# A change to a kernel

A Trainium2 kernel in raw Bass. Each change is traced through the code before it is run; then its result is given, and at the end why.

## The inputs

From the reference program:

~~~python
kernel_name = 'mk_xattn_ffn_d1_seqx_r2_272f84'
~~~

The reference program's inputs, by name, type and shape:

~~~text
x: float32 [2, 1024, 2048]
ctx_4096: float32 [2, 2048, 2048]
L0_xattn_x1_scale: float32 [1]
L0_xattn_x1_zp: float32 [1]
L0_xattn_x2_scale: float32 [1]
L0_xattn_x2_zp: float32 [1]
L0_ffn_W_base: float32 [2048, 2048]
L0_ffn_b_base: float32 [2048]
L0_ffn_W_router: float32 [8, 2048]
L0_ffn_lora_A: float32 [8, 16, 2048]
L0_ffn_lora_B: float32 [8, 2048, 16]
~~~

## The kernel

This version passes the check below. Parts that the changes do not touch are left out, as marked.

~~~python
import concourse.bass as bass
from concourse import mybir
from contextlib import ExitStack
FP32 = mybir.dt.float32
FP16 = mybir.dt.float16
I32 = mybir.dt.int32
ALU = mybir.AluOpType
ACT = mybir.ActivationFunctionType
AX = mybir.AxisListType
P = 128
BATCH = 2
TOKENS = 1024
D = 2048
KT = D // P
JT = D // P
CH = 512
NC = TOKENS // CH
# ... lines 18 to 23 stand in the diff
SCALING = 2.0
HALF = KT // 2
LN_STEPS = 6
EXPONENT = 0x7F800000
def xattn_ffn(nc, x, xT, ctx, s1, z1, s2, z2, w_t, w_n, bias, ar_a, ar_r, b_t, outT):
    es = ExitStack()
    with es:
        base = (nc.sbuf_base + 31) // 32 * 32
        at = {"top": base}
        def take(name, nbytes):
            at[name] = at["top"]
            at["top"] += (nbytes + 31) // 32 * 32
            return at[name]
        def place(name, shape, dtype, offset):
            return nc.alloc_sbuf_tensor_at(name, shape, dtype, offset=offset)
        def small(name, shape, dtype=FP32):
            n = 1
            for d in shape[1:]:
                n *= d
# ... lines 43 to 53 stand in the diff
        rows_n = [2, 1]
        rows, norm, q1n = [], [], []
        for b in range(BATCH):
# ... lines 57 to 59 left out
            norm.append([place(f"norm{b}_{s}", [P, D], FP32, o + (n + s) * D * 4) for s in range(n)])
            q1n.append([place(f"q1n{b}_{s}", [P, D], FP16, o + 2 * n * D * 4 + s * D * 2) for s in range(n)])
        ctx_f = [place(f"ctx_f{s}", [P, HALF, P], FP32, C + s * HALF * P * 4) for s in range(4)]
# ... lines 63 to 71 stand in the diff
        hwT = place("hwT", [P, BATCH * TOKENS], FP32, C)
        shiftB = place("shiftB", [P, BATCH * TOKENS], FP32, C + BATCH * TOKENS * 4)
        rstdB = place("rstdB", [P, BATCH * TOKENS], FP32, CR)
        meanB = place("meanB", [P, BATCH * TOKENS], FP32, ACC)
# ... lines 76 to 82 stand in the diff
        ones16 = small("ones16", [P, P], FP16)
        onesF = small("onesF", [P, P])
        b_f = [small(f"b_f{s}", [P, P]) for s in range(2)]
        stats = [small(f"stats{s}", [P, 4, 6]) for s in range(2)]
# ... lines 87 to 96 stand in the diff
        spread = small("spread", [P, P])
        colt = small("colt", [P, 2])
        lower = small("lower", [P, E, E])
# ... lines 100 to 106 left out
        def pc(i):
            return par[:, i:i + 1]
        S1, Z1, S2, Z2 = pc(0), pc(1), pc(2), pc(3)
# ... lines 110 to 116 stand in the diff
        bank = [es.enter_context(nc.psum_tensor(f"bank{i}", [P, CH], FP32)) for i in range(8)]
        scratch = nc.dram_tensor("scratch", [8, P], FP32, kind="Internal").ap()
        def sem(name):
            return es.enter_context(nc.semaphore(name))
# ... lines 121 to 126 left out
        ln_norm = sem("ln_norm")
        ln_affine = sem("ln_affine")
        ln_round = sem("ln_round")
# ... lines 130 to 135 left out
        bound_in = sem("bound_in")
# ... lines 137 to 146 left out
        x2_done = sem("x2_done")
        hi_done = sem("hi_done")
        lo_done = sem("lo_done")
        acc_zero = sem("acc_zero")
        acc_step = sem("acc_step")
        acc_done = sem("acc_done")
        stat_ready = sem("stat_ready")
        ar_landed = sem("ar_landed")
        ar_max = sem("ar_max")
        ar_scaled = sem("ar_scaled")
        ar_hi = sem("ar_hi")
        ar_lo = sem("ar_lo")
        asum_ready = sem("asum_ready")
        h_ready = sem("h_ready")
        nat_step = sem("nat_step")
# ... lines 162 to 164 left out
        hw_ready = sem("hw_ready")
        hw_step = sem("hw_step")
# ... lines 167 to 177 stand in the diff
        w_summed = sem("w_summed")
        w_step = sem("w_step")
# ... lines 180 to 186 left out
        g_ready = sem("g_ready")
        g_taken = sem("g_taken")
        u_step = sem("u_step")
# ... lines 190 to 200 stand in the diff
            def settle():
# ... lines 202 to 208 stand in the diff
                if before is not None:
                    sp.wait_ge(ctx_round, before)
                settle()
                sp.dma_start(ctx_f[slot][:, :, :],
                             ctx[b, bass.ds(j, 1), :, hh * HALF:(hh + 1) * HALF, :].rearrange("a p k n -> (a p) k n")
                             ).then_inc(ctx_landed[slot], 16)
            def load_x2(b, j, c, slot, before):
                if before is not None:
                    sp.wait_ge(lo_done, before)
                    sp.wait_ge(acc_done, before)
                settle()
                sp.dma_start(x2[slot][:, :], xT[bass.ds(j * P, P), b * TOKENS + c * CH:b * TOKENS + (c + 1) * CH]
                             ).then_inc(x2_landed[slot], 16)
            for s in range(2):
                load_rows(s, 0, s, None)
            for k in range(4):
                load_ctx(0, k // 2, k % 2, k, None)
# ... lines 226 to 248 stand in the diff
                sp.dma_start(ar_f[:, :, E * R:AR], ar_r).then_inc(ar_landed, 16)
            def load_w(j, before):
                for s in range(2):
                    if before is not None:
                        sp.wait_ge(w_summed, 2 * before - 1 + s)
# ... lines 254 to 275 left out
            def second(i, last):
                for jj in range(2):
                    j = 2 * i + jj
                    if not (last and jj == 1):
                        load_w(j + 1, j + 1)
                    for c in range(4):
                        store(j, 4 * j + c, c)
                    if not last:
                        load_b(j + 2, jj, 4 * j + 4)
# ... lines 285 to 287 left out
            for c in range(4):
                sp.wait_ge(stored[c], 16 * JT)
        @block.scalar
# ... lines 291 to 302 stand in the diff
                    A.activation(q1T[b][:, h * HALF:(h + 1) * HALF, bass.ds(t * P, P)],
                                 bank[4 + h][:, :].bitcast(FP16).rearrange("p (k t) -> p k t", t=P),
                                 ACT.Copy).then_inc(q1T_copied, 1)
# ... lines 306 to 308 left out
            def y_out(n, g, k):
                if k % 2 == 0:
                    act.wait_ge(col_ready, g + 1)
                    A.activation(colt[:, k // 2:k // 2 + 1], bank[6 + k // 2][:, CH - 1:CH], ACT.Copy, scale=ND1S).then_inc(col_taken, 1)
                    act.wait_ge(col_taken, g + 1)
                act.wait_ge(y_ready, n + 1)
                A.activation(bank[k][:, :], bank[k][:, :], ACT.Identity, bias=colt[:, k // 2:k // 2 + 1], scale=S12).then_inc(y_affine, 1)
            def hi_out(n, b, j, c, k):
# ... lines 317 to 345 stand in the diff
                y_out(n0 + 3, 2 * gi + 1, 3)
                hi_out(n0 + 2, b, 2 * i + 1, 0, 2)
                hi_out(n0 + 3, b, 2 * i + 1, 1, 3)
                if not last:
                    for k in range(2, 4):
                        ctx_affine_of(k, 4 * gi + 4 + k, gi + 2)
            with act.Fori(0, JT // 2) as i:
                first(i, 0, i, False)
# ... lines 354 to 361 stand in the diff
                    act.wait_ge(w_step, 4 * j + 1 + s)
                    A.activation(w_r[s][:, :], w_r[s][:, :], ACT.Copy, accum_out=wst[:, s, 1:2]).then_inc(w_summed, 1)
            def w_high(j, slot):
                act.wait_ge(w_scaled, j + 1)
                for s in range(2):
                    act.wait_ge(wf_landed[s], 16 * (j + 1))
                    A.activation(w_p[slot][0][:, s * HALF:(s + 1) * HALF, :], w_f[s][:, :, :], ACT.Copy,
                                 scale=wst[:, slot, 4:5]).then_inc(w_hi, 1)
            w_sums(0)
            w_high(0, 0)
            for b in range(BATCH):
                act.wait_ge(nat_step, 4 * b + 3)
# ... lines 374 to 389 stand in the diff
                for jj in range(2):
                    j = 2 * i + jj + 1
                    w_sums(j + 1)
                    act.wait_ge(g_ready, 4 * j)
                    w_high(j + 1, jj)
# ... lines 395 to 401 stand in the diff
            V.memset(colt[:, :], 0.0)
            V.reciprocal(IS1, S1)
# ... lines 404 to 430 left out
            V.tensor_scalar(DDS, T2, S12, float(D), ALU.mult, ALU.mult).then_inc(par_step, 1)
            dve.wait_ge(par_step, 5)
            V.tensor_scalar(T0, T0, S12, float(D), ALU.mult, ALU.mult).then_inc(par_step, 1)
# ... lines 434 to 439 stand in the diff
                for q in range(4):
# ... lines 441 to 447 stand in the diff
                V.tensor_scalar(lnt[:, s, 0:1], mv[s][:, 1:2], EPS, None, ALU.add).then_inc(ln_step, 1)
            def ln_body(T, b, s):
                dve.wait_ge(ln_std, T + 1)
                V.reciprocal(lnt[:, s, 1:2], std1[:, bass.ds(T, 1)]).then_inc(ln_step, 1)
                dve.wait_ge(ln_step, LN_STEPS * T + 4)
                V.tensor_scalar(lnt[:, s, 2:3], lnt[:, s, 1:2], lnt[:, s, 1:2], lnt[:, s, 0:1], ALU.mult, ALU.mult).then_inc(ln_step, 1)
# ... lines 454 to 463 stand in the diff
                    dve.wait_ge(q1_turned, turned)
# ... lines 465 to 477 stand in the diff
                V.scalar_tensor_tensor(bnd[:, :], m, -1.0, m, ALU.mult, ALU.max).then_inc(bound_step, 1)
                dve.wait_ge(bound_step, v + 1)
                V.scalar_tensor_tensor(bnd[:, :], std1[:, b * TT:(b + 1) * TT], SQRT_D, bnd[:, :], ALU.mult, ALU.add).then_inc(bound_step, 1)
                dve.wait_ge(bound_step, v + 2)
                V.tensor_reduce(red[:, 0:1], bnd[:, :], AX.X, ALU.max).then_inc(bound_step, 1)
# ... lines 483 to 494 left out
            def ctx_round_of(k, h, free):
# ... lines 496 to 498 left out
                dst = ctx_q[k // 2][:, (k % 2) * HALF:(k % 2 + 1) * HALF, :]
# ... lines 500 to 502 left out
            def x2_of(n, k, landed):
                dve.wait_ge(x2_landed[k], landed)
                dve.wait_ge(y_affine, n + 1)
                V.tensor_tensor(x2[k][:, :], bank[k][:, :], x2[k][:, :], ALU.add).then_inc(x2_done, 1)
            def lo_of(n, b, j, c, k):
                dve.wait_ge(hi_done, n + 1)
                V.scalar_tensor_tensor(x2p[b][:, bass.ds(j, 1), 1, c * CH:(c + 1) * CH].rearrange("p a t -> p (a t)"),
# ... lines 510 to 527 stand in the diff
                    ln_head(TT + i, 1, 0, 16 * (TT // 2 + 1) + 16 * i)
                x2_of(n0, 0, 16 * (gi + 1))
# ... lines 530 to 533 left out
                if b == 0:
                    ln_tail(TT + i, 1, 0, 2 * (TT + i))
# ... lines 536 to 545 stand in the diff
                lo_of(n0 + 3, b, 2 * i + 1, 1, 3)
            with dve.Fori(0, JT // 2) as i:
                first(i, 0, i, False)
            bound(1)
# ... lines 550 to 572 stand in the diff
                    V.tensor_reduce(wst[:, s, 0:1], w_r[s][:, :], AX.X, ALU.max, apply_absolute_value=True).then_inc(w_step, 1)
                dve.wait_ge(w_step, 4 * j + 2)
# ... lines 575 to 590 left out
            def w_low(j, slot):
                for s in range(2):
                    dve.wait_ge(w_hi, 2 * j + s + 1)
                    V.scalar_tensor_tensor(w_p[slot][1][:, s * HALF:(s + 1) * HALF, :].rearrange("p k o -> p (k o)"),
                                           w_f[s][:, :, :].rearrange("p k o -> p (k o)"), wst[:, slot, 4:5],
                                           w_p[slot][0][:, s * HALF:(s + 1) * HALF, :].rearrange("p k o -> p (k o)"),
                                           ALU.mult, ALU.subtract).then_inc(w_lo, 1)
            w_bound_of(0, 0)
            w_scale_of(0, 0)
            w_low(0, 0)
# ... lines 601 to 614 stand in the diff
                V.tensor_tensor(nv[:, VE, g], nv[:, VE, g], nv[:, RS, g], ALU.subtract).then_inc(nat_step, 1)
                dve.wait_ge(nat_std, b + 1)
                V.reciprocal(nv[:, RS, g], nv[:, STD, g]).then_inc(nat_step, 1)
                dve.wait_ge(nat_step, v + 5)
# ... lines 619 to 625 left out
                V.tensor_tensor(nv[:, RS, g], nv[:, MR, g], nv[:, RS, g], ALU.mult).then_inc(route_step, 1)
                dve.wait_ge(route_step, w + 4)
                V.tensor_scalar(nv[:, RSX, g], nv[:, RS, g], xs[:, b, 1:2], None, ALU.mult)
                V.tensor_tensor(nv[:, MR, g], nv[:, RS, g], nv[:, MEAN, g], ALU.mult)
                V.tensor_scalar(nv[:, SH, g], nat[:, 0, g], ND2S, DDS, ALU.mult, ALU.add)
# ... lines 631 to 644 stand in the diff
                                           nv[:, NSM, b * TT + t:b * TT + t + 1], h[:, E * R:AR], ALU.mult, ALU.add)
                V.memset(red[:, 0:1], 0.0).then_inc(route_step, 1)
# ... lines 647 to 673 left out
                V.tensor_scalar(tile1[:, 1, :], tile1[:, 1, :], asc[:, 1:2], SCALING, ALU.mult, ALU.mult).then_inc(hw_step, 1)
                dve.wait_ge(hw_step, 2 * b + 1)
                V.tensor_tensor(ex[:, :, :], ex[:, :, :], tile1[:, 1, :].unsqueeze(2).to_broadcast([P, TT, E]), ALU.mult).then_inc(hw_step, 1)
                dve.wait_ge(hw_step, 2 * b + 2)
# ... lines 678 to 707 stand in the diff
                V.scalar_tensor_tensor(u[c][:, :], meanB[:, t], wst[:, slot, 6:7], u[c][:, :], ALU.mult, ALU.add).then_inc(u_step, 1)
                dve.wait_ge(u_step, 3 * n + 1)
                V.scalar_tensor_tensor(u[c][:, :], shiftB[:, t], bias_s[:, bass.ds(j, 1)], u[c][:, :], ALU.add, ALU.add).then_inc(u_step, 1)
                dve.wait_ge(u_step, 3 * n + 2)
                V.scalar_tensor_tensor(u[c][:, :], src[:, :, 1, :].rearrange("p a t -> p (a t)"), xs[:, b, 1:2], u[c][:, :], ALU.mult, ALU.add).then_inc(u_step, 1)
                dve.wait_ge(u_step, 3 * n + 3)
                V.scalar_tensor_tensor(u[c][:, :], src[:, :, 0, :].rearrange("p a t -> p (a t)"), xs[:, b, 1:2], u[c][:, :], ALU.mult, ALU.add).then_inc(u_ready, 1)
            def n_mod(c):
                return c % 2
# ... lines 717 to 731 stand in the diff
                    second_j(2 * i + 1 + jj, 1 - jj, True, False)
            second_j(JT - 1, 1, False, False)
        @block.gpsimd
        def _(pool):
            G = nc.gpsimd
# ... lines 737 to 744 left out
            def roundtrip(src, done, value, row, out_sem, in_sem, count):
                pool.wait_ge(done, value)
# ... lines 747 to 772 stand in the diff
        def _(pe):
            M = nc.tensor
            pe.wait_ge(par_step, 8)
            def turn(T, b, t, s):
                pe.wait_ge(q1_ready, T + 1)
                for h in range(2):
                    if not (isinstance(T, int) and T == 0):
                        pe.wait_ge(q1T_copied, 2 * T - 1 + h)
                    dst = bank[4 + h][:, :].bitcast(FP16)
                    for k in range(HALF):
                        kk = h * HALF + k
                        ins = M.transpose(dst[:, k * P:(k + 1) * P], q1n[b][s][:, kk * P:(kk + 1) * P], ident16[:, :])
                    ins.then_inc(q1_turned, 1)
            def row_sums(b):
                for t in range(TT):
                    g = b * TT + t
                    for k in range(KT):
                        ins = M.matmul(bank[7][:, g:g + 1], q1T[b][:, k, t * P:(t + 1) * P], ones16[:, 0:1], start=(k == 0), stop=(k == KT - 1))
# ... lines 791 to 797 left out
            def product(b, g, k0, taken):
                slot = k0 // 2
# ... lines 800 to 802 left out
                for k in range(KT):
                    ins = M.matmul(bank[6 + slot][:, CH - 1:CH], ctx_q[slot][:, k, :], ones16[:, 0:1], start=(k == 0), stop=(k == KT - 1))
                ins.then_inc(col_ready, 1)
                for c in range(NC):
                    if taken:
                        pe.wait_ge(x2_done, 2 * g + c - 3)
                    for k in range(KT):
                        ins = M.matmul(bank[k0 + c][:, :], ctx_q[slot][:, k, :], q1T[b][:, k, c * CH:(c + 1) * CH],
# ... lines 811 to 819 left out
            pe.wait_ge(q1T_copied, 4 * TT)
            pe.wait_ge(col_taken, JT)
# ... lines 822 to 873 stand in the diff
                    for k in range(KT):
                        for q, (wh, xh) in enumerate(((0, 0), (0, 1), (1, 0))):
                            M.matmul(dst, w_p[slot][wh][:, k, :], x2p[b][:, k, xh, t], start=(k == 0 and q == 0), stop=False)
                    M.matmul(dst, b_f[slot][:, :], hwT[:, c * CH:(c + 1) * CH], start=False, stop=True).then_inc(g_ready, 1)
# ... lines 878 to 914 left out
~~~

## The check

Each version is built for the chip and then run in the instruction-level simulator with its race detector on. The run must end, and the outputs must be finite and agree with the reference within bounds. A version can fail by a data race, a semaphore race, a deadlock, NaN or inf, wrong values, a read of memory that it has not written, or a refusal by the build. The simulator fills memory that was never written with NaN and refuses most reads of bytes that still belong to an earlier tile. The race detector takes semaphore waits and drains, with what follows from them, as order. Queue order serves between TensorE's matmuls and transposes, except in the row-tile case below; on another engine it does not order a compute instruction's write after an earlier compute instruction's read, whatever the distance. It also counts as data races, when nothing orders them, two engines on one PSUM bank and 32-partition quadrant, reads included; two matmuls from different row tiles of one tiling mode into one bank and quadrant; and two Pool instructions in which different Q7 cores both read or both write the same 16 partitions, the cores being counted from each operand's start partition. A wait on an engine's compute instruction covers its earlier compute instructions. Most reads of SBUF or PSUM bytes last written under another tensor's name are refused, padding included.

## Change 1, to the kernel above

~~~diff
--- before.py
+++ after.py
@@ -18,6 +18,7 @@
 TT = TOKENS // P
 E, R = 8, 16
 AR = E * R + E
+AR1 = AR + 1
 EPS = 1e-5
 ROUND = 1.5 * 2.0 ** 23
 SQRT_D = 46.0
@@ -43,11 +44,11 @@
             return place(name, shape, dtype, take(name, n * (2 if dtype == FP16 else 4)))
         XB = [take(f"xb{b}", JT * 2 * TOKENS * 2) for b in range(BATCH)]
         Q = take("q", KT * TOKENS * 2)
-        C = take("c", 4 * HALF * P * 4 + 1024)
+        C = take("c", KT * AR * 4 + 2 * KT * AR1 * 2)
         CR = take("cr", 2 * KT * P * 2)
         XT = take("xt", 4 * CH * 4)
         SQ = take("sq", CH * 4)
-        ACC = take("acc", 2 * TOKENS * 4)
+        ACC = take("acc", BATCH * TOKENS * 4)
         x2p = [place(f"x2p{b}", [P, JT, 2, TOKENS], FP16, XB[b]) for b in range(BATCH)]
         q1T = [place("q1T0", [P, KT, TOKENS], FP16, XB[1]), place("q1T1", [P, KT, TOKENS], FP16, Q)]
         rows_at = [XB[0], XB[1] + KT * TOKENS * 2]
@@ -63,9 +64,9 @@
         ctx_q = [place(f"ctx_q{s}", [P, KT, P], FP16, CR + s * KT * P * 2) for s in range(2)]
         x2 = [place(f"x2_{s}", [P, CH], FP32, XT + s * CH * 4) for s in range(4)]
         sq = place("sq", [P, CH], FP32, SQ)
-        acc = [place(f"acc{s}", [P, TOKENS], FP32, ACC + s * TOKENS * 4) for s in range(2)]
+        acc = [place(f"acc{b}", [P, TOKENS], FP32, ACC + b * TOKENS * 4) for b in range(BATCH)]
         ar_f = place("ar_f", [P, KT, AR], FP32, C)
-        ar_p = [place(f"ar_p{s}", [P, KT, AR], FP16, C + KT * AR * 4 + s * KT * AR * 2) for s in range(2)]
+        ar_p = [place(f"ar_p{s}", [P, KT, AR1], FP16, C + KT * AR * 4 + s * KT * AR1 * 2) for s in range(2)]
         w_p = [[place(f"w_p{s}_{h}", [P, KT, P], FP16, Q + (2 * s + h) * KT * P * 2) for h in range(2)] for s in range(2)]
         w_f = [place(f"w_f{s}", [P, HALF, P], FP32, Q + 4 * KT * P * 2 + s * HALF * P * 4) for s in range(2)]
         w_r = [place(f"w_r{s}", [P, D // 2], FP32, Q + 4 * KT * P * 2 + (2 + s) * HALF * P * 4) for s in range(2)]
@@ -76,7 +77,6 @@
         gt = place("gt", [P, TT, E, E], FP32, XT)
         eq = place("eq", [P, TT, E, E], FP32, XT + CH * 4)
         cent = place("cent", [P, TT, E, R], FP32, XT + 2 * CH * 4)
-        diag = place("diag", [P, 4, P], FP32, SQ)
         u = x2
         ident16 = small("ident16", [P, P], FP16)
         identF = small("identF", [P, P])
@@ -87,10 +87,10 @@
         mv = [small(f"mv{s}", [P, 2]) for s in range(2)]
         mean1 = small("mean1", [P, BATCH * TT])
         std1 = small("std1", [P, BATCH * TT])
-        lnt = small("lnt", [P, 2, 6])
-        par = small("par", [P, 24])
+        lnt = small("lnt", [P, 2, 8])
+        par = small("par", [P, 25])
         asum = small("asum", [P, AR])
-        nat = small("nat", [P, 3, BATCH * TT])
+        nat = small("nat", [P, 2, BATCH * TT])
         nv = small("nv", [P, 8, BATCH * TT])
         bnd = small("bnd", [P, TT])
         red = small("red", [P, 4])
@@ -110,7 +110,7 @@
         IS1, IS2, C1, C2, D1, D2 = pc(4), pc(5), pc(6), pc(7), pc(8), pc(9)
         RC1, RC2, LO1, HI1, LO2, HI2 = pc(10), pc(11), pc(12), pc(13), pc(14), pc(15)
         S12, ND1S, ND2S, DDS, YB = pc(16), pc(17), pc(18), pc(19), pc(20)
-        T0, T1, T2 = pc(21), pc(22), pc(23)
+        T0, T1, T2, NIS1 = pc(21), pc(22), pc(23), pc(24)
         xs = small("xs", [P, 2, 2])
         asc = small("asc", [P, 2])
         assert at["top"] <= nc.sbuf_usable_end, (at["top"], nc.sbuf_usable_end)
@@ -167,11 +167,9 @@
         nat_prev = sem("nat_prev")
         b_step = sem("b_step")
         pool_step = sem("pool_step")
-        hw_turned = sem("hw_turned")
-        hwT_copied = sem("hwT_copied")
-        diag_ready = sem("diag_ready")
-        spread_ready = sem("spread_ready")
-        spread_copied = sem("spread_copied")
+        nat_ready = sem("nat_ready")
+        filled = sem("filled")
+        fill_copied = sem("fill_copied")
         wr_landed = [sem(f"wr_landed{s}") for s in range(2)]
         wf_landed = [sem(f"wf_landed{s}") for s in range(2)]
         b_landed = [sem(f"b_landed{s}") for s in range(2)]
@@ -190,11 +188,16 @@
         u_ready = sem("u_ready")
         stored = [sem(f"stored{s}") for s in range(4)]
         ITERS = BATCH * JT // 2
+        MEAN, VE, STD, RS, RSX, MR, SH, NSM = range(8)
+        H_BANKS = [[4, 5, 0], [1, 2, 3]]
+        def h_tile(b, t):
+            return bank[H_BANKS[b][t // 3]][:, (t % 3) * AR1:(t % 3 + 1) * AR1]
+        FILLS = 4 * NC
+        def fill_bank(b, f):
+            return bank[H_BANKS[0][(b * FILLS + f) % 3]]
         block = es.enter_context(nc.Block())
         @block.sync
         def _(sp):
-            def one(ap):
-                return ap.rearrange("(a b) -> a b", a=1).partition_broadcast(P) if False else ap
             for i, src in enumerate((s1, z1, s2, z2)):
                 sp.dma_start(par[:, i:i + 1], src.rearrange("(a b) -> a b", a=1).to_broadcast([P, 1])).then_inc(par_landed, 16)
             sp.dma_start(bias_s[:, :], bias).then_inc(par_landed, 16)
@@ -202,7 +205,7 @@
                 sp.wait_ge(par_landed, 16 * 5)
             def load_rows(T, b, s, before):
                 if before is not None:
-                    sp.wait_ge(ln_norm, before)
+                    sp.wait_ge(ln_affine, before)
                 settle()
                 sp.dma_start(rows[b][s][:, :], x[bass.ds(T, 1), :, :].rearrange("a p d -> (a p) d")).then_inc(rows_landed[s], 16)
             def load_ctx(b, j, hh, slot, before):
@@ -226,23 +229,28 @@
             with sp.Fori(1, TT // 2) as i:
                 for s in range(2):
                     load_rows(2 * i + s, 0, s, 2 * i - 1 + s)
+            load_rows(TT, 1, 0, None)
             for k in range(4):
                 load_x2(0, k // 2, k % 2, k, None)
-            def loads(i, b, gi, last):
-                nb, ni = (b, i + 1) if last == "" else (b + 1, 0)
-                if b == 0:
-                    load_rows(TT + i, 1, 0, TT + i)
-                if last == "end":
-                    return
-                for k in range(4):
-                    load_ctx(nb, 2 * ni + k // 2, k % 2, k, 4 * gi + k + 1)
-                for k in range(4):
-                    load_x2(nb, 2 * ni + k // 2, k % 2, k, 4 * gi + k + 1)
-            with sp.Fori(0, JT // 2 - 1) as i:
-                loads(i, 0, i, "")
-            loads(JT // 2 - 1, 0, JT // 2 - 1, "next")
-            with sp.Fori(0, JT // 2 - 1) as i:
-                loads(i, 1, i + JT // 2, "")
+            for k in range(4):
+                load_ctx(0, 2 + k // 2, k % 2, k, k + 1)
+            def loads(i, gi, rows_too, xb, xi, cb, ci):
+                if rows_too:
+                    load_rows(TT + 1 + i, 1, 0, TT + 1 + i)
+                for k in (0, 4, 5, 1, 2, 6, 7, 3):
+                    if k < 4:
+                        load_x2(xb, 2 * xi + k // 2, k % 2, k, 4 * gi + k + 1)
+                    elif ci is not None:
+                        k -= 4
+                        load_ctx(cb, 2 * ci + k // 2, k % 2, k, 4 * gi + 5 + k)
+            N = JT // 2
+            with sp.Fori(0, N - 2) as i:
+                loads(i, i, True, 0, i + 1, 0, i + 2)
+            loads(N - 2, N - 2, True, 0, N - 1, 1, 0)
+            loads(N - 1, N - 1, False, 1, 0, 1, 1)
+            with sp.Fori(0, N - 2) as i:
+                loads(i, i + N, False, 1, i + 1, 1, i + 2)
+            loads(N - 2, ITERS - 2, False, 1, N - 1, 1, None)
             sp.wait_ge(ctx_round, 2 * BATCH * JT)
             sp.dma_start(ar_f[:, :, 0:E * R], ar_a).then_inc(ar_landed, 16)
             with nc.allow_non_contiguous_dma(reason="eight columns of the router"):
@@ -291,12 +299,12 @@
         def _(act):
             A = nc.scalar
             act.wait_ge(par_step, 8)
-            def ln_std_of(T, s, K):
+            def ln_std_of(T, s):
                 act.wait_ge(ln_step, LN_STEPS * T + 3)
                 A.activation(std1[:, bass.ds(T, 1)], lnt[:, s, 0:1], ACT.Sqrt).then_inc(ln_std, 1)
             def ln_affine_of(T, b, s):
                 act.wait_ge(ln_norm, T + 1)
-                A.activation(norm[b][s][:, :], norm[b][s][:, :], ACT.Identity, bias=Z1, scale=IS1).then_inc(ln_affine, 1)
+                A.activation(norm[b][s][:, :], rows[b][s][:, :], ACT.Identity, bias=lnt[:, s, 5:6], scale=lnt[:, s, 4:5]).then_inc(ln_affine, 1)
             def ln_copy(T, t, b):
                 for h in range(2):
                     act.wait_ge(q1_turned, 2 * T + h + 1)
@@ -317,29 +325,36 @@
                 act.wait_ge(x2_done, n + 1)
                 A.activation(x2p[b][:, bass.ds(j, 1), 0, c * CH:(c + 1) * CH].rearrange("p a t -> p (a t)"),
                              x2[k][:, :], ACT.Copy, scale=xs[:, b, 0:1]).then_inc(hi_done, 1)
-            with act.Fori(0, TT // 2) as i:
+            ln_std_of(0, 0)
+            ln_affine_of(0, 0, 0)
+            ln_std_of(1, 1)
+            ln_affine_of(1, 0, 1)
+            ln_copy(0, 0, 0)
+            with act.Fori(1, TT // 2) as i:
                 for s in range(2):
-                    ln_std_of(2 * i + s, s, None)
+                    ln_std_of(2 * i + s, s)
                     ln_affine_of(2 * i + s, 0, s)
-                    ln_copy(2 * i + s, 2 * i + s, 0)
+                    ln_copy(2 * i + s - 1, 2 * i + s - 1, 0)
+            ln_copy(TT - 1, TT - 1, 0)
             for k in range(4):
                 ctx_affine_of(k, k, 1)
             def first(i, b, gi, last):
                 n0 = 4 * gi
                 if b == 0:
-                    ln_std_of(TT + i, 0, None)
+                    ln_std_of(TT + i, 0)
                 y_out(n0, 2 * gi, 0)
                 if b == 0:
                     ln_affine_of(TT + i, 1, 0)
                 y_out(n0 + 1, 2 * gi, 1)
-                if isinstance(i, int) and i == 0 or True:
-                    pass
                 act.wait_ge(xscale_ready, b + 1)
                 hi_out(n0, b, 2 * i, 0, 0)
                 hi_out(n0 + 1, b, 2 * i, 1, 1)
                 if not last:
                     for k in range(2):
                         ctx_affine_of(k, 4 * gi + 4 + k, gi + 2)
+                else:
+                    act.wait_ge(ar_scaled, 1)
+                    A.activation(ar_p[0][:, :, 0:AR], ar_f[:, :, :], ACT.Copy, scale=asc[:, 0:1]).then_inc(ar_hi, 1)
                 y_out(n0 + 2, 2 * gi + 1, 2)
                 if b == 0:
                     ln_copy(TT + i, i, 1)
@@ -354,8 +369,6 @@
             with act.Fori(0, JT // 2 - 1) as i:
                 first(i, 1, i + JT // 2, False)
             first(JT // 2 - 1, 1, ITERS - 1, True)
-            act.wait_ge(ar_scaled, 1)
-            A.activation(ar_p[0][:, :, :], ar_f[:, :, :], ACT.Copy, scale=asc[:, 0:1]).then_inc(ar_hi, 1)
             def w_sums(j):
                 for s in range(2):
                     act.wait_ge(wr_landed[s], 16 * (j + 1))
@@ -374,16 +387,11 @@
                 A.activation(nv[:, 2, b * TT:(b + 1) * TT], nv[:, 1, b * TT:(b + 1) * TT], ACT.Sqrt).then_inc(nat_std, 1)
                 act.wait_ge(route_step, 14 * b + 10)
                 A.activation(ex[:, :, :], logit[:, :, :], ACT.Exp).then_inc(route_exp, 1)
-                for c in range(NC):
-                    act.wait_ge(hw_turned, NC * b + c + 1)
-                    A.activation(hwT[:, (NC * b + c) * CH:(NC * b + c + 1) * CH], bank[6 + c][:, :], ACT.Copy).then_inc(hwT_copied, 1)
-            def second(i, last):
-                for jj in range(2):
-                    j = 2 * i + jj
-                    if not (last and jj == 1):
-                        w_sums(j + 1)
-                        act.wait_ge(g_ready, 4 * j)
-                        w_high(j + 1, 1 - jj)
+                for f in range(FILLS):
+                    dst = (rstdB, meanB, shiftB, hwT)[f // NC]
+                    t0 = (NC * b + f % NC) * CH
+                    act.wait_ge(filled, FILLS * b + f + 1)
+                    A.activation(dst[:, t0:t0 + CH], fill_bank(b, f)[:, :], ACT.Copy).then_inc(fill_copied, 1)
             w_sums(1)
             w_high(1, 1)
             with act.Fori(0, JT // 2 - 1) as i:
@@ -395,7 +403,6 @@
         @block.vector
         def _(dve):
             V = nc.vector
-            act_par = 0
             dve.wait_ge(par_landed, 16 * 5)
             V.memset(ones16[:, :], 1.0)
             V.memset(onesF[:, :], 1.0)
@@ -434,6 +441,7 @@
             dve.wait_ge(par_step, 6)
             V.scalar_tensor_tensor(YB, T0, -1.0, T0, ALU.mult, ALU.max).then_inc(par_step, 1)
             dve.wait_ge(const_ready, 2)
+            V.tensor_scalar(NIS1, IS1, -1.0, None, ALU.mult)
             V.tensor_copy(ident16[:, :], identF[:, :]).then_inc(par_step, 1)
             def ln_head(T, b, s, landed):
                 dve.wait_ge(rows_landed[s], landed)
@@ -441,7 +449,7 @@
                     ins = V.bn_stats(stats[s][:, q, :], rows[b][s][:, q * 512:(q + 1) * 512])
                 ins.then_inc(ln_step, 1)
                 dve.wait_ge(ln_step, LN_STEPS * T + 1)
-                V.memset(lnt[:, s, 5:6], 0.0)
+                V.memset(lnt[:, s, 7:8], 0.0)
                 V.bn_aggr(mv[s][:, :], stats[s][:, :, :].rearrange("p a m -> p (a m)")).then_inc(ln_step, 1)
                 dve.wait_ge(ln_step, LN_STEPS * T + 2)
                 V.tensor_copy(mean1[:, bass.ds(T, 1)], mv[s][:, 0:1])
@@ -454,10 +462,10 @@
                 dve.wait_ge(ln_step, LN_STEPS * T + 5)
                 V.tensor_scalar(lnt[:, s, 3:4], lnt[:, s, 2:3], -0.5, 1.5, ALU.mult, ALU.add).then_inc(ln_step, 1)
                 dve.wait_ge(ln_step, LN_STEPS * T + 6)
-                V.tensor_tensor(lnt[:, s, 4:5], lnt[:, s, 3:4], lnt[:, s, 1:2], ALU.mult).then_inc(ln_round, 1)
+                V.scalar_tensor_tensor(lnt[:, s, 4:5], lnt[:, s, 3:4], lnt[:, s, 1:2], IS1, ALU.mult, ALU.mult)
+                V.scalar_tensor_tensor(lnt[:, s, 6:7], lnt[:, s, 3:4], lnt[:, s, 1:2], NIS1, ALU.mult, ALU.mult).then_inc(ln_round, 1)
                 dve.wait_ge(ln_round, 2 * T + 1)
-                V.tensor_scalar(norm[b][s][:, :], rows[b][s][:, :], mv[s][:, 0:1], lnt[:, s, 4:5],
-                                ALU.subtract, ALU.mult).then_inc(ln_norm, 1)
+                V.scalar_tensor_tensor(lnt[:, s, 5:6], mv[s][:, 0:1], lnt[:, s, 6:7], Z1, ALU.mult, ALU.add).then_inc(ln_norm, 1)
             def ln_tail(T, b, s, turned):
                 dve.wait_ge(ln_affine, T + 1)
                 if turned is not None:
@@ -465,13 +473,6 @@
                 V.tensor_scalar(q1n[b][s][:, :], norm[b][s][:, :], ROUND, RC1, ALU.add, ALU.subtract).then_inc(ln_round, 1)
                 dve.wait_ge(ln_round, 2 * T + 2)
                 V.tensor_scalar(q1n[b][s][:, :], q1n[b][s][:, :], LO1, HI1, ALU.max, ALU.min).then_inc(q1_ready, 1)
-            def pow2_scale(src, scale, inverse, top, step, v):
-                V.tensor_scalar(src.bitcast(I32), src.bitcast(I32), EXPONENT, None, ALU.bitwise_and).then_inc(step, 1)
-                dve.wait_ge(step, v + 1)
-                V.reciprocal(scale, src)
-                V.tensor_scalar(inverse, src, 2.0 ** -top, None, ALU.mult).then_inc(step, 1)
-                dve.wait_ge(step, v + 2)
-                V.tensor_scalar(scale, scale, 2.0 ** top, None, ALU.mult)
             def bound(b):
                 m = mean1[:, b * TT:(b + 1) * TT]
                 v = 6 * b
@@ -510,18 +511,48 @@
                                        x2[k][:, :], xs[:, b, 0:1],
                                        x2p[b][:, bass.ds(j, 1), 0, c * CH:(c + 1) * CH].rearrange("p a t -> p (a t)"),
                                        ALU.mult, ALU.subtract).then_inc(lo_done, 1)
-            def ln_pair(i, turned):
+            ln_head(0, 0, 0, 16)
+            ln_body(0, 0, 0)
+            ln_head(1, 0, 1, 16)
+            ln_tail(0, 0, 0, None)
+            ln_body(1, 0, 1)
+            ln_head(2, 0, 0, 32)
+            ln_tail(1, 0, 1, None)
+            ln_body(2, 0, 0)
+            with dve.Fori(1, TT // 2 - 1) as i:
                 for s in range(2):
-                    ln_head(2 * i + s, 0, s, 16 * (i + 1))
-                    ln_body(2 * i + s, 0, s)
-                    ln_tail(2 * i + s, 0, s, turned(s))
-            ln_pair(0, lambda s: None)
-            with dve.Fori(1, TT // 2) as i:
-                ln_pair(i, lambda s: 4 * i - 2 + 2 * s)
+                    ln_head(2 * i + s + 1, 0, 1 - s, 16 * (i + 1 + s))
+                    ln_tail(2 * i + s, 0, s, 4 * i - 2 + 2 * s)
+                    ln_body(2 * i + s + 1, 0, 1 - s)
+            ln_head(TT - 1, 0, 1, 16 * (TT // 2))
+            ln_tail(TT - 2, 0, 0, 2 * TT - 6)
+            ln_body(TT - 1, 0, 1)
+            ln_tail(TT - 1, 0, 1, 2 * TT - 4)
             bound(0)
             for k in range(4):
                 ctx_round_of(k, k, None)
             xscale(0)
+            def ar_bound():
+                V.memset(ar_p[0][:, :, AR:AR1], 1.0)
+                V.memset(ar_p[1][:, :, AR:AR1], 0.0)
+                dve.wait_ge(ar_landed, 32)
+                V.tensor_reduce(red[:, 0:1], ar_f[:, :, :], AX.XY, ALU.max, apply_absolute_value=True).then_inc(ar_max, 1)
+                dve.wait_ge(ar_max, 1)
+                V.tensor_scalar(red[:, 1:2], red[:, 0:1], 1e-30, None, ALU.max).then_inc(ar_max, 1)
+            def ar_scale():
+                dve.wait_ge(bound_in, 16 * 3)
+                V.tensor_reduce(red[:, 2:3], spread[:, :], AX.X, ALU.max).then_inc(ar_max, 1)
+                dve.wait_ge(ar_max, 3)
+                V.tensor_scalar(red[:, 2:3].bitcast(I32), red[:, 2:3].bitcast(I32), EXPONENT, None, ALU.bitwise_and).then_inc(ar_max, 1)
+                dve.wait_ge(ar_max, 4)
+                V.reciprocal(red[:, 3:4], red[:, 2:3])
+                V.tensor_scalar(asc[:, 1:2], red[:, 2:3], 2.0 ** -14, None, ALU.mult).then_inc(ar_max, 1)
+                dve.wait_ge(ar_max, 5)
+                V.tensor_scalar(asc[:, 0:1], red[:, 3:4], 2.0 ** 14, None, ALU.mult).then_inc(ar_scaled, 1)
+            def ar_low():
+                dve.wait_ge(ar_hi, 1)
+                V.scalar_tensor_tensor(ar_p[1][:, :, 0:AR], ar_f[:, :, :], asc[:, 0:1],
+                                       ar_p[0][:, :, 0:AR], ALU.mult, ALU.subtract).then_inc(ar_lo, 1)
             def first(i, b, gi, last):
                 n0 = 4 * gi
                 if b == 0:
@@ -536,10 +567,14 @@
                 if not last:
                     ctx_round_of(0, 4 * gi + 4, n0 + 2)
                     ctx_round_of(1, 4 * gi + 5, n0 + 2)
+                else:
+                    ar_scale()
                 lo_of(n0 + 1, b, 2 * i, 1, 1)
                 x2_of(n0 + 2, 2, 16 * (gi + 1))
                 x2_of(n0 + 3, 3, 16 * (gi + 1))
                 lo_of(n0 + 2, b, 2 * i + 1, 0, 2)
+                if last:
+                    ar_low()
                 if not last:
                     ctx_round_of(2, 4 * gi + 6, n0 + 4)
                     ctx_round_of(3, 4 * gi + 7, n0 + 4)
@@ -550,23 +585,8 @@
             xscale(1)
             with dve.Fori(0, JT // 2 - 1) as i:
                 first(i, 1, i + JT // 2, False)
+            ar_bound()
             first(JT // 2 - 1, 1, ITERS - 1, True)
-            dve.wait_ge(ar_landed, 32)
-            V.tensor_reduce(red[:, 0:1], ar_f[:, :, :], AX.XY, ALU.max, apply_absolute_value=True).then_inc(ar_max, 1)
-            dve.wait_ge(ar_max, 1)
-            V.tensor_scalar(red[:, 1:2], red[:, 0:1], 1e-30, None, ALU.max).then_inc(ar_max, 1)
-            dve.wait_ge(bound_in, 16 * 3)
-            V.tensor_reduce(red[:, 2:3], spread[:, :], AX.X, ALU.max).then_inc(ar_max, 1)
-            dve.wait_ge(ar_max, 3)
-            V.tensor_scalar(red[:, 2:3].bitcast(I32), red[:, 2:3].bitcast(I32), EXPONENT, None, ALU.bitwise_and).then_inc(ar_max, 1)
-            dve.wait_ge(ar_max, 4)
-            V.reciprocal(red[:, 3:4], red[:, 2:3])
-            V.tensor_scalar(asc[:, 1:2], red[:, 2:3], 2.0 ** -14, None, ALU.mult).then_inc(ar_max, 1)
-            dve.wait_ge(ar_max, 5)
-            V.tensor_scalar(asc[:, 0:1], red[:, 3:4], 2.0 ** 14, None, ALU.mult).then_inc(ar_scaled, 1)
-            dve.wait_ge(ar_hi, 1)
-            V.scalar_tensor_tensor(ar_p[1][:, :, :].rearrange("p k r -> p (k r)"), ar_f[:, :, :].rearrange("p k r -> p (k r)"), asc[:, 0:1],
-                                   ar_p[0][:, :, :].rearrange("p k r -> p (k r)"), ALU.mult, ALU.subtract).then_inc(ar_lo, 1)
             def w_bound_of(j, slot):
                 for s in range(2):
                     dve.wait_ge(wr_landed[s], 16 * (j + 1))
@@ -601,14 +621,18 @@
             dve.wait_ge(asum_ready, 1)
             dve.wait_ge(stat_ready, BATCH)
             V.tensor_copy(asum[:, :], bank[7][:, 64:64 + AR])
-            V.tensor_copy(nat[:, :, :].rearrange("p a g -> p (a g)"), bank[7][:, 0:3 * BATCH * TT]).then_inc(nat_prev, 1)
+            V.tensor_copy(nat[:, :, :].rearrange("p a g -> p (a g)"), bank[7][:, 0:2 * BATCH * TT]).then_inc(nat_prev, 1)
             dve.wait_ge(nat_prev, 3)
-            MEAN, VE, STD, RS, RSX, MR, SH, NSM = range(8)
             def natural(b):
                 g = slice(b * TT, (b + 1) * TT)
                 v = 4 * b - 1
-                V.tensor_scalar(nv[:, MEAN, g], nat[:, 1, g], 1.0 / D, None, ALU.mult)
-                V.tensor_scalar(nv[:, VE, g], nat[:, 2, g], 1.0 / D, EPS, ALU.mult, ALU.add).then_inc(nat_step, 1)
+                dve.wait_ge(h_ready, (b + 1) * TT)
+                for q, n in enumerate(H_BANKS[b]):
+                    t0, t1 = 3 * q, min(3 * q + 3, TT)
+                    V.tensor_scalar(nv[:, MEAN, b * TT + t0:b * TT + t1],
+                                    bank[n][:, 0:(t1 - t0) * AR1].rearrange("p (t r) -> p t r", r=AR1)[:, :, AR],
+                                    xs[:, b, 1:2], 1.0 / D, ALU.mult, ALU.mult)
+                V.tensor_scalar(nv[:, VE, g], nat[:, 1, g], 1.0 / D, EPS, ALU.mult, ALU.add).then_inc(nat_step, 1)
                 dve.wait_ge(nat_step, v + 2)
                 V.tensor_tensor(nv[:, RS, g], nv[:, MEAN, g], nv[:, MEAN, g], ALU.mult).then_inc(nat_step, 1)
                 dve.wait_ge(nat_step, v + 3)
@@ -631,14 +655,13 @@
                 V.tensor_scalar(nv[:, NSM, g], nv[:, MEAN, g], xs[:, b, 0:1], -1.0, ALU.mult, ALU.mult)
                 V.tensor_scalar(tile1[:, 0, :], nv[:, RS, g], xs[:, b, 1:2], asc[:, 1:2], ALU.mult, ALU.mult).then_inc(route_step, 1)
                 dve.wait_ge(route_step, w + 5)
+                V.memset(red[:, 0:1], 0.0).then_inc(nat_ready, 1)
             def route(b):
                 w = 14 * b
                 for t in range(TT):
-                    h = bank[3 * b + t // 3][:, (t % 3) * AR:(t % 3 + 1) * AR]
-                    if t == 0:
-                        dve.wait_ge(h_ready, (b + 1) * TT)
+                    h = h_tile(b, t)
                     if t == 0 and b > 0:
-                        dve.wait_ge(hw_turned, NC * b)
+                        dve.wait_ge(filled, FILLS * b)
                     V.scalar_tensor_tensor(cent[:, t, :, :].rearrange("p e r -> p (e r)"), asum[:, 0:E * R],
                                            nv[:, NSM, b * TT + t:b * TT + t + 1], h[:, 0:E * R], ALU.mult, ALU.add)
                     V.scalar_tensor_tensor(logit[:, t, :], asum[:, E * R:AR],
@@ -678,30 +701,18 @@
                 for t in range(TT):
                     ins = V.tensor_tensor(cent[:, t, :, :], cent[:, t, :, :], ex[:, t, :].unsqueeze(2).to_broadcast([P, E, R]), ALU.mult)
                 ins.then_inc(hw_ready, 1)
-            def spreads(b):
-                for c in range(NC):
-                    for m, (src, dst) in enumerate(((RSX, rstdB), (MR, meanB), (SH, shiftB))):
-                        n = (NC * b + c) * 3 + m
-                        if n:
-                            dve.wait_ge(spread_ready, n)
-                        for q in range(4):
-                            ins = V.tensor_scalar(diag[:, q, :], identF[:, :], nv[:, src, b * TT + c * 4 + q:b * TT + c * 4 + q + 1], None, ALU.mult)
-                        ins.then_inc(diag_ready, 1)
-                        dve.wait_ge(spread_ready, n + 1)
-                        V.tensor_copy(dst[:, (NC * b + c) * CH:(NC * b + c + 1) * CH], bank[6][:, :]).then_inc(spread_copied, 1)
             for b in range(BATCH):
                 natural(b)
                 route(b)
-            for b in range(BATCH):
-                dve.wait_ge(h_ready, BATCH * TT)
-                spreads(b)
-            def out_of(n, j, c, slot, stored_at):
+            def out_of(n, j, c, slot, stored_at, first_time):
                 b, cc = c // NC, c % NC
                 t = slice(c * CH, (c + 1) * CH)
                 src = x2p[b][:, bass.ds(j, 1), :, cc * CH:(cc + 1) * CH]
                 v = 4 * n
                 if stored_at is not None:
                     dve.wait_ge(stored[c], stored_at)
+                if first_time:
+                    dve.wait_ge(fill_copied, FILLS * (b + 1))
                 dve.wait_ge(g_ready, n + 1)
                 V.scalar_tensor_tensor(u[c][:, :], bank[6 + n_mod(c)][:, :], wst[:, slot, 5:6], rstdB[:, t], ALU.mult, ALU.mult).then_inc(g_taken, 1)
                 dve.wait_ge(g_taken, n + 1)
@@ -717,15 +728,15 @@
             def second_j(j, jj, prep, first_time):
                 def s_at():
                     return None if first_time else 16 * j
-                out_of(4 * j, j, 0, jj, s_at())
+                out_of(4 * j, j, 0, jj, s_at(), first_time)
                 if prep:
                     w_bound_of(j + 1, 1 - jj)
-                out_of(4 * j + 1, j, 1, jj, s_at())
+                out_of(4 * j + 1, j, 1, jj, s_at(), first_time)
                 if prep:
                     w_scale_of(j + 1, 1 - jj)
                     w_low(j + 1, 1 - jj)
-                out_of(4 * j + 2, j, 2, jj, s_at())
-                out_of(4 * j + 3, j, 3, jj, s_at())
+                out_of(4 * j + 2, j, 2, jj, s_at(), first_time)
+                out_of(4 * j + 3, j, 3, jj, s_at(), first_time)
             second_j(0, 0, True, True)
             with dve.Fori(0, JT // 2 - 1) as i:
                 for jj in range(2):
@@ -747,26 +758,25 @@
                 pool.dma_start(scratch[row, :].rearrange("(p a) -> p a", a=1), src).then_inc(out_sem, 16)
                 pool.wait_ge(out_sem, count)
                 pool.dma_start(spread[:, :], scratch[row:row + 1, :].to_broadcast([P, P])).then_inc(in_sem, 16)
-            def sums(n, k):
+            def sums(n, k, b):
                 c = k % 2
                 t = slice(c * CH, (c + 1) * CH)
                 pool.wait_ge(x2_done, n + 1)
-                G.tensor_tensor(acc[0][:, t], acc[0][:, t], x2[k][:, :], ALU.add)
                 G.tensor_tensor(sq[:, :], x2[k][:, :], x2[k][:, :], ALU.mult).then_inc(acc_step, 1)
                 pool.wait_ge(acc_step, n + 1)
-                G.tensor_tensor(acc[1][:, t], acc[1][:, t], sq[:, :], ALU.add).then_inc(acc_done, 1)
+                G.tensor_tensor(acc[b][:, t], acc[b][:, t], sq[:, :], ALU.add).then_inc(acc_done, 1)
                 pool.wait_ge(acc_done, n + 1)
             for b in range(BATCH):
-                if b:
-                    pool.wait_ge(stat_ready, 1)
-                G.memset(acc[0][:, :], 0.0)
-                G.memset(acc[1][:, :], 0.0).then_inc(acc_zero, 1)
-                pool.wait_ge(acc_zero, b + 1)
+                G.memset(acc[b][:, :], 0.0).then_inc(acc_zero, 1)
+            pool.wait_ge(acc_zero, BATCH)
+            for b in range(BATCH):
                 roundtrip(red[:, 1:2], bound_step, 6 * b + 4, b, bound_out, bound_in, 16 * (b + 1))
-                with pool.Fori(0, JT // 2) as i:
+                with pool.Fori(0, JT // 2 - b) as i:
                     for k in range(4):
-                        sums(4 * (i + b * (JT // 2)) + k, k)
+                        sums(4 * (i + b * (JT // 2)) + k, k, b)
             roundtrip(red[:, 1:2], ar_max, 2, 2, bound_out, bound_in, 48)
+            for k in range(4):
+                sums(4 * (ITERS - 1) + k, k, BATCH - 1)
             for j in range(JT):
                 roundtrip(wst[:, 0, 2:3], w_bound, j + 1, 3, w_out, w_in, 16 * (j + 1))
         @block.tensor
@@ -822,52 +832,64 @@
             row_sums(1)
             def stat_sums(b):
                 pe.wait_ge(acc_done, (b + 1) * JT * NC)
-                for a in range(2):
-                    for t in range(TT):
-                        g = (1 + a) * BATCH * TT + b * TT + t
-                        ins = M.matmul(bank[7][:, g:g + 1], acc[a][:, t * P:(t + 1) * P], onesF[:, 0:1], start=True, stop=True)
+                for t in range(TT):
+                    g = BATCH * TT + b * TT + t
+                    ins = M.matmul(bank[7][:, g:g + 1], acc[b][:, t * P:(t + 1) * P], onesF[:, 0:1], start=True, stop=True)
                 ins.then_inc(stat_ready, 1)
-            stat_sums(0)
             with pe.Fori(0, JT // 2) as i:
                 product(1, JT + 2 * i, 0, True)
                 product(1, JT + 2 * i + 1, 2, True)
+            def h_products(b):
+                for t in range(TT):
+                    if b == 0 and t == 6:
+                        pe.wait_ge(x2_done, 4 * ITERS)
+                    for k in range(KT):
+                        for q, (xh, ah) in enumerate(((0, 0), (0, 1), (1, 0))):
+                            ins = M.matmul(h_tile(b, t), x2p[b][:, k, xh, t * P:(t + 1) * P], ar_p[ah][:, k, :],
+                                           start=(k == 0 and q == 0), stop=(k == KT - 1 and q == 2))
+                    ins.then_inc(h_ready, 1)
             pe.wait_ge(ar_lo, 1)
+            h_products(0)
             pe.wait_ge(col_taken, BATCH * JT)
             for h in range(2):
                 for k in range(KT):
-                    ins = M.matmul(bank[7][:, 64:64 + AR], ones16[:, :], ar_p[h][:, k, :], start=(h == 0 and k == 0), stop=(h == 1 and k == KT - 1))
+                    ins = M.matmul(bank[7][:, 64:64 + AR], ones16[:, :], ar_p[h][:, k, 0:AR], start=(h == 0 and k == 0), stop=(h == 1 and k == KT - 1))
             ins.then_inc(asum_ready, 1)
+            for b in range(BATCH):
+                stat_sums(b)
             pe.wait_ge(lo_done, BATCH * JT * NC)
-            for b in range(BATCH):
-                for t in range(TT):
-                    dst = bank[3 * b + t // 3][:, (t % 3) * AR:(t % 3 + 1) * AR]
-                    for k in range(KT):
-                        for q, (xh, ah) in enumerate(((0, 0), (0, 1), (1, 0))):
-                            ins = M.matmul(dst, x2p[b][:, k, xh, t * P:(t + 1) * P], ar_p[ah][:, k, :],
-                                           start=(k == 0 and q == 0), stop=(k == KT - 1 and q == 2))
-                    ins.then_inc(h_ready, 1)
-                if b == 0:
-                    stat_sums(1)
-            for b in range(BATCH):
-                pe.wait_ge(hw_ready, b + 1)
-                for c in range(NC):
-                    if b:
-                        pe.wait_ge(hwT_copied, NC * (b - 1) + c + 1)
+            h_products(1)
+            def fills(b):
+                for f in range(FILLS):
+                    F = FILLS * b + f
+                    m, c = f // NC, f % NC
+                    if m == 0 and c == 0:
+                        pe.wait_ge(nat_ready, b + 1)
+                        if b == 0:
+                            pe.wait_ge(hw_ready, 1)
+                    if m == 3 and c == 0:
+                        pe.wait_ge(hw_ready, b + 1)
+                    if F > 2:
+                        pe.wait_ge(fill_copied, F - 2)
                     for q in range(4):
-                        ins = M.transpose(bank[6 + c][:, q * P:(q + 1) * P], cent[:, 4 * c + q, :, :].rearrange("p e r -> p (e r)"), identF[:, :])
-                    ins.then_inc(hw_turned, 1)
-            pe.wait_ge(hwT_copied, BATCH * NC)
-            for n in range(3 * BATCH * NC):
-                pe.wait_ge(diag_ready, n + 1)
-                if n:
-                    pe.wait_ge(spread_copied, n)
-                M.matmul(bank[6][:, :], onesF[:, :], diag[:, :, :].rearrange("p q t -> p (q t)"), start=True, stop=True).then_inc(spread_ready, 1)
-            pe.wait_ge(spread_copied, 3 * BATCH * NC)
+                        g = b * TT + 4 * c + q
+                        if m < 3:
+                            src = (RSX, MR, SH)[m]
+                            ins = M.matmul(fill_bank(b, f)[:, q * P:(q + 1) * P], nv[:, src, g:g + 1].to_broadcast([P, P]), identF[:, :],
+                                           start=True, stop=True)
+                        else:
+                            ins = M.transpose(fill_bank(b, f)[:, q * P:(q + 1) * P], cent[:, 4 * c + q, :, :].rearrange("p e r -> p (e r)"), identF[:, :])
+                    ins.then_inc(filled, 1)
+            fills(0)
             def base_tile(j, slot, first_time):
                 pe.wait_ge(w_lo, 2 * j + 2)
                 pe.wait_ge(b_step, 2 * j + 2)
                 for c in range(4):
                     b, t = c // NC, slice((c % NC) * CH, (c % NC + 1) * CH)
+                    if first_time and c % NC == 0:
+                        if b:
+                            fills(b)
+                        pe.wait_ge(fill_copied, FILLS * (b + 1))
                     dst = bank[6 + c % 2][:, :]
                     if not (first_time and c < 2):
                         pe.wait_ge(g_taken, 4 * j + c - 1)
~~~

### Trace

1. The hunks, in order.
 - AR1 = 137. C becomes 16·136·4 + 2·16·137·2 = 17472 bytes. ACC keeps its size. acc is now per batch, ar_p has a column more, and diag is gone.
 - lnt, par and nat change shape, and NIS1 is par column 24.
 - The spread, diag and hwT semaphores give way to nat_ready, filled and fill_copied. H_BANKS and fill_bank are added.
 - SP: load_rows waits on ln_affine, rows TT load early with no wait, and ctx loads run one group further ahead.
 - ACT: the affine reads rows with lnt scale and bias. Copies lag by one T, the ar high part moves into the last group, and fills are copied out.
 - DVE: LN is software pipelined, the ar work moves into the last group, MEAN comes from the extra h column, and spreads are gone.
 - Pool: one accumulator per batch, with the ar roundtrip before the last group's sums.
 - PE: h_products(0) runs early, stat_sums later, and fills are made by matmul.

2. LN arithmetic. Lnt column 4 is col3·rstd·IS1. Column 6 is the same with NIS1. Column 5 is mean·col6 + Z1. The affine `rows·lnt4 + lnt5` equals ((x−mean)·rstd)·IS1 + Z1, as before. NIS1 reads IS1, which an earlier DVE reciprocal wrote, with par_step waits in between. The values close.

3. LN counters. DVE order is head0, body0, head1, tail0, body1, head2, tail1, body2, then for i=1: head3, tail2, body3, head4, tail3, body4. For i=2: head5, tail4, body5, head6, tail5, body6. Heads and bodies alternate, so ln_step reaches 6T+1.. in order. On ln_round, body T gives 2T+1 and tail T gives 2T+2. Does body T+2 overwrite lnt columns that ACT still reads for T? Tail T waits `ln_affine, T + 1` before it, so no. Does ACT overwrite norm[s] while tail T reads it? The affine for T+2 needs ln_norm T+3, which follows the ln_round wait of tail T. That closes too. The turned value for T=6 is 10, matching the turns of T=4.

4. SP rows. rows_landed[0] serves T = 0, 2, 4, 6 and then T = 8. The batch 0 loop is `load_rows(2 * i + s, 0, s, 2 * i - 1 + s)`. For i=3, T=6 waits for ln_affine 5, and T=7 waits for ln_affine 6. The new line then follows: `load_rows(TT, 1, 0, None)`. Its bytes are in the second half of XB[1], so does anything else own them? rows_at[1] starts past q1T0, and no earlier tile is there, so the data does not conflict.

5. The same load increments `rows_landed[s]` with s=0. Is T=6's load known to have landed when T=8's is issued? T=6 should take the count from 48 to 64, and T=8 from 64 to 80. DVE's consumer of T=6 is head6, `16 * (i + 1 + s)` with i=2, s=1, that is 64. Between the two issues SP waits only for ln_affine 6, the affine of T=5. That needs body5, which DVE issues before head6. So the affine of T=5 can finish with T=6 still in flight, and SP issues T=7 and at once T=8. `settle()` waits only on par_landed, already full.

6. Can the wait at 64 then be met by T=8's increments? The Trainium skill's DMA page says completion is not FIFO per issuing engine, and that two DMAs in flight on one semaphore can pass a wait early through the later one's engine completions. Both are 128-partition copies over the 16 engines. Nothing waits on rows_landed[0] ≥ 64 before the T=8 issue, and no SP wait implies it. The old code gated T=8 on ln_norm 8, which does imply head6 and head7. That gate is removed. The wait of head6 can therefore be met by different increments: a semaphore race, with stale rows as its consequence.

7. Are other loads alike? For x2, slot k's next load waits `lo_done` and `acc_done` at 4gi+k+1, which imply the old load was consumed. For ctx, the wait is ctx_round 4gi+5+k, the round of group gi+1 in that slot. The first extra loads wait k+1. Group numbers run to 15 for x2 and ctx with no gap. Rows 9 and on wait `TT + 1 + i`, the affine of T=8+i. These are all single in flight.

8. Deadlock around ar. ar_bound comes after group 14 on DVE. By then the 64 ctx rounds are issued, lo_done is 60, and Pool's loops cover 8+7 groups, so acc_done is 60. SP passes and loads ar. Pool then waits ar_max 2, which ar_bound gives, runs the roundtrip and gives bound_in 48 to ar_scale. The last sums wait x2_done 61 to 64 afterwards. No cycle appears.

9. The ar_p memset lands on bytes of ctx_f slots 2 and 3 (offset 8704 on). The last readers are DVE ctx rounds of group 15. The middle lines of ctx_round_of are left out, so their inner wait cannot be checked here.

10. PSUM. h_products(0) uses banks 4, 5 and 0. Banks 4 and 5 were copied out (`q1T_copied, 4 * TT`), and bank 0 is gated at t=6 by `x2_done, 4 * ITERS`. Three tiles take 411 columns, so they fit a bank. Batch 1 uses banks 1, 2, 3 after lo_done. Fills of batch 0 wait nat_ready 1 and hw_ready 1, after DVE's reads of banks 4, 5, 0. Reuse is gated by fill_copied F−2. Fills of batch 1 wait nat_ready 2.

11. Overlays. meanB over acc: stat_sums for both precede the fills on PE, and ACT writes only after filled. shiftB over ar_p: h_products(1) is earlier on PE. The fill matmul broadcasts nv as the stationary operand against identF, which gives nv[n] on every partition. out_of waits fill_copied 8 or 16 on first use, so it reads written bytes.

12. Weighing. The rest traces clean apart from the unseen lines in step 9. The fault in steps 5 and 6 is reached early, in the LN phase, and rests on missing order rather than on timing. Forecast: the check stops on rows_landed[0] as a semaphore race. The residual chance is that the detector treats increments from one queue as ordered.

Verdict before the run: it fails with a semaphore race (chance of passing: 24 in 100).

### Result

The version failed with a semaphore race.

~~~text
SemaphoreRace: SP (I-171) increments semaphore 103:rows_landed0 from 64 to 80 and is not ordered after DVE (I-1366)'s wait for it >= 64, which can be met by SP (I-158) (incremented it to 64) and also by this update: on hardware the wait may pass after either.
~~~

## Trying a fix

Step 5 found it. SP I-158 is the load of T=6, taking `rows_landed0` from 48 to 64; I-171 is `load_rows(TT, 1, 0, None)`, to 80; I-1366 is head6's wait for 64. The load needs `ln_affine` 7: the affine of T=6 follows body6 and so head6.

~~~diff
--- before.py
+++ after.py
@@ -230,5 +230,5 @@
                 for s in range(2):
                     load_rows(2 * i + s, 0, s, 2 * i - 1 + s)
-            load_rows(TT, 1, 0, None)
+            load_rows(TT, 1, 0, TT - 1)
             for k in range(4):
                 load_x2(0, k // 2, k % 2, k, None)
~~~

Waiting for `ln_affine` 7 puts the increment to 80 after the wait for 64, through `ln_norm` 7. The affine of T=6 needs only batch 0 rows, issued earlier on SP, so no cycle forms. Loads of T=9 and on already wait for their predecessor's affine. A later fault may have been hidden: the `ar_p` memset against the last reads of `ctx_f` rests on left-out lines, and the new fills and PSUM reuse have not run yet. Chance of passing: 76 in 100.

The patched version failed with a data race.

~~~text
RaceCondition: Single-core race (core 0)
WRITE(red_111) without proper synchronization with prior op WRITE(red_111) which is DVE instruction #603, but this WRITE is only synchronized with DVE instructions through #602.
Prior Instruction I-1896 : DVE Memset wait:S[route_step]>=5 out=[dt.float32@red_111_set:[[4, 128], [1, 1]]] mode=Const constant=0  update:S[nat_ready]++1
Current Instruction I-1913 : DVE Memset out=[dt.float32@red_111_set:[[4, 128], [1, 1]]] mode=Const constant=0  update:S[route_step]++1
~~~

### A second try, on top of the first

The first fault is gone: the run now gets past the LN phase to the router, where a fault it had hidden shows. DVE memset I-1896, which waits `route_step` 5 and increments `nat_ready`, is the line change 1 added at the end of `natural`, for batch 0. I-1913 is route's `V.memset(red[:, 0:1], 0.0).then_inc(route_step, 1)`. Both write the same `red` column. Between them the printed part of `route(0)` issues its per-tile operations with no wait, since `filled` is awaited only for b > 0, so DVE is known complete only through #602, one short of the memset, #603. A repair must make DVE see its own memset complete. `nat_ready` already counts it, so a wait for b + 1 at that place serves both batches and leaves PE's early start of the fills alone.

~~~diff
--- before.py
+++ after.py
@@ -657,4 +657,5 @@
                 dve.wait_ge(route_step, w + 5)
                 V.memset(red[:, 0:1], 0.0).then_inc(nat_ready, 1)
+                dve.wait_ge(nat_ready, b + 1)
             def route(b):
                 w = 14 * b
~~~

`nat_ready` reaches b + 1 by the memset just before the wait, so the wait cannot block, and route's memset is then ordered after it. In batch 1 the `hw_step` waits of route already cover the older write. The remaining risk is in what has not run: the fills into banks 4, 5 and 0, their copies over `acc` and `ar_p`, and `u` over the routing tiles. Traced by counts these close, apart from left-out lines of `route`. Chance of passing: 79 in 100.

The patched version passed the check.

The run confirms both edits together; the version was not run on a chip. `TT - 1` cures the load fault. It gives up issuing batch 1's first rows before the affine of T=6, and the four `load_x2` calls behind them on SP, which have no such wait of their own, are held with them. The wait on `nat_ready` orders the two memsets and holds DVE there until its own memset is complete; both write 0.0, so the column's value was never at stake. The wait is not the only repair, as "A repair must make DVE see its own memset complete" has it: the added memset could instead have written a column that nothing else near it writes. No printed line shows another place to mend.

## Why change 1 failed

The deciding rule stands behind the message: an increment that can also meet a wait must be ordered after that wait, or after the increments that the wait counted. Before the change, T=8's load waited for `ln_norm` 8, which lies behind `ln_head(6)` and its wait. The Trainium skill's DMA page supports the rule, since two DMAs in flight on one semaphore can pass a wait early, with stale partitions seen on trn2. A chip could be harmed too: `bn_stats` could read stale rows (not run).

The second fault has its own rule: the race detector takes waits and drains as order, and it does not take DVE's queue order as order between two writes of one column. Before the change `natural` had no memset of `red`, so route's memset had no such partner.

The trace in hindsight. The forecast was right. Step 5 decided it: it set `ln_affine` 6 against the order of body5 and head6, and step 6 carried this to the two increments. Recounted and holding: waits 5 and 6 for T=6 and T=7, the head wait of 64, C at 17472 bytes, 64 ctx rounds, `acc_done` 60, and fill waits of 8 and 16.

The trace never looked at the column that the `nat_ready` memset writes, and the run after the first fix contradicts "The rest traces clean" in step 12 for that line.

Step 9 rested on left-out lines of `ctx_round_of`. The result settles the doubt in step 12: increments from one queue did not count as ordered after the wait. The patched version's pass leaves no checker fault in the overlays and banks of steps 9 to 11; it settles nothing there for a chip.

To carry over. When a prefetch is hoisted and its wait dropped, check that the wait it still inherits implies that the consumer passed its wait on the previous load of the same semaphore, or that the loads which that wait counts have landed in full. An inherited wait one tile short is not enough. When an instruction is added only to carry a signal, check the bytes it writes against the next write of them.
